# A change to a kernel

A Trainium2 kernel in raw Bass. Each change is traced through the code before it is run; then its result is given, and at the end why.

## The inputs

From the reference program:

~~~python
kernel_name = 'mk_vit_tower_d2_tok_img1024_r4_69effc'
~~~

The reference program's inputs, by name, type and shape:

~~~text
x: float32 [64, 3, 96, 96]
L0_tok_W_lin: float32 [256, 768]
L0_tok_b_lin: float32 [256]
L0_tok_class_token: float32 [1, 1, 256]
L0_tok_position_embeddings: float32 [1, 37, 256]
L0_attn_Wq: float32 [256, 256]
L0_attn_bq: float32 [256]
L0_attn_Wkv: float32 [32, 256]
L0_attn_bkv: float32 [32]
L0_attn_Wo: float32 [256, 256]
L0_attn_bo: float32 [256]
L0_ffn_proj: float32 [256, 16]
L0_ffn_C1: float32 [16, 128]
L0_ffn_Win1: float32 [257, 128]
L0_ffn_Wout1: float32 [1024, 128]
L0_ffn_C2: float32 [16, 128]
L0_ffn_Win2: float32 [1025, 128]
L0_ffn_Wout2: float32 [256, 128]
L1_attn_W_write: float32 [256, 256]
L1_attn_W_read: float32 [256, 256]
L1_attn_W_beta: float32 [2, 256]
L1_attn_decay: float32 [2]
L1_ffn_W1: float32 [8, 256, 1024]
L1_ffn_b1: float32 [8, 1024]
L1_ffn_W2: float32 [8, 1024, 256]
L1_ffn_b2: float32 [8, 256]
L1_ffn_Wr: float32 [256, 8]
L1_ffn_br: float32 [8]
~~~

## The kernel

This version passes the check below. Parts that the changes do not touch are left out, as marked.

~~~python
from contextlib import ExitStack, contextmanager
import concourse.bass as bass
from concourse import mybir
ALU = mybir.AluOpType
ACT = mybir.ActivationFunctionType
F32 = mybir.dt.float32
I32 = mybir.dt.int32
AX_X = mybir.AxisListType.X
B, TOK, D = 64, 37, 256
IPT = 3
R = IPT * TOK
NT = -(-B // IPT)
PAIRS = NT // 2
# ... lines 14 to 19 left out
H1 = 2
# ... lines 21 to 24 left out
RW = 2 * D
# ... lines 26 to 40 left out
def offsets(pack, start=0):
    at, out = 0, {}
# ... lines 43 to 46 left out
def build(nc, x_h, pack1_h, pack2_h, packc_h, w1_h, w2_h, out_h):
# ... lines 48 to 52 left out
    a_rows = nc.dram_tensor("a_rows", (H1, NT * R, TOK), F32).ap()
    x_rows = nc.dram_tensor("x_rows", (1 + NT * R, 2 * D), F32).ap()
    with ExitStack() as top:
# ... lines 56 to 63 left out
        tokens = sb("tokens", NT * RW)
# ... lines 65 to 116 left out
        def psem(name):
            phase_sems.append(nc.alloc_semaphore(name=f"p{len(blocks)}_{name}"))
            return phase_sems[-1]
        def pair(name):
            return [psem(f"{name}{j}") for j in range(2)]
# ... lines 122 to 134 left out
        def at(eng, i, shift=0, total=PAIRS):
            if isinstance(i, int):
                return (i + shift, i + shift + 1) if 0 <= i + shift < total else None
            return (eng.snap(i + shift), eng.snap(i + shift + 1))
        def run_turns(eng, turn, ahead=0, behind=0, total=PAIRS):
            for i in range(-ahead, behind + 1):
                turn(i)
            with eng.Fori(behind + 1, total - ahead) as i:
                turn(i)
            for i in range(total - ahead, total + behind):
                turn(i)
        def wait_free(eng, semaphore, n):
            if not (isinstance(n, int) and n == 0):
                eng.wait_ge(semaphore, n)
        def other_slot_free(eng, semaphores, pair_at, j, count=1):
# ... lines 150 to 161 left out
        wc = carver(work)
# ... lines 163 to 191 left out
        with phase():
# ... lines 193 to 196 left out
            powered = pair("powered")
            normed = pair("normed")
            turned = pair("turned")
            xt_ready = pair("xt_ready")
# ... lines 201 to 205 left out
            setup = psem("setup")
            pos_ready = psem("pos_ready")
            zero_ready = psem("zero_ready")
            block = enter(nc.Block())
            @block.sync
            def _(sp):
                embed_w = at1["w_q"][0]
                sp.dma_start(pack1[:, 0:embed_w], pack1_h[:, 0:embed_w]).then_inc(in_params, 16)
                def turn(i):
                    for j in range(2):
                        wait_free(sp, embedded[j], i)
                        sp.dma_start(xp[j], x_h[bass.ds(2 * i + j, 1)].rearrange("o p n -> (o p) n")).then_inc(x_in[j], 16)
# ... lines 218 to 223 left out
            def _(pe):
# ... lines 225 to 241 left out
                def turn_rows(pair_at, j):
# ... lines 243 to 245 left out
                    pe.wait_ge(normed[j], n1)
                    wait_free(pe, xt_ready[j], i)
# ... lines 248 to 250 left out
                    mm.then_inc(turned[j], 1)
                def queries_keys_values(pair_at, j):
# ... lines 253 to 255 left out
                    pe.wait_ge(xt_ready[j], n1)
# ... lines 257 to 263 left out
                    for m in range(IPT):
# ... lines 265 to 268 left out
                    for lo in (0, HP):
                        for m in range(IPT):
# ... lines 271 to 275 left out
                def turn(i):
                    last, this = at(pe, i, -1), at(pe, i)
                    embed(this, 0)
                    turn_rows(last, 1)
                    queries_keys_values(last, 0)
                    embed(this, 1)
                    turn_rows(this, 0)
                    queries_keys_values(last, 1)
                run_turns(pe, turn, behind=1)
            @block.vector
            def _(dve):
# ... lines 287 to 292 left out
                def add_and_norm(pair_at, j):
# ... lines 294 to 296 left out
                    h = tokens[0:R, bass.ds((2 * i + j) * RW, D)]
# ... lines 298 to 300 left out
                    dve.wait_ge(powered[j], n1)
                    wait_free(dve, turned[j], i)
                    norm_apply(xn[j], h, j).then_inc(normed[j], 1)
                def queries_keys_values(pair_at, j):
# ... lines 305 to 311 left out
                    nc.vector.tensor_scalar(k_rep[:, bass.ds((2 * i + j) * TOK, TOK)], bank[6 + j][0:KR, 0:TOK],
                                            p1("b_k", KR), None, ALU.add).then_inc(k_out[j], 1)
                    for lo in (0, HP):
                        rows = slice(lo, lo + TOK)
                        nc.vector.tensor_tensor(
                            v_rep[rows, bass.ds((2 * i + j) * IPT * HD, IPT * HD)].rearrange("p (m d) -> p m d", m=IPT),
                            bank[6 + j][rows, R:R + IPT * HD].rearrange("p (m d) -> p m d", m=IPT),
                            p1("b_v")[rows, :].unsqueeze(1).broadcast_to([TOK, IPT, HD]), ALU.add).then_inc(v_out[j], 1)
                def turn(i):
                    last, this = at(dve, i, -1), at(dve, i)
                    add_and_norm(this, 0)
                    queries_keys_values(last, 0)
                    add_and_norm(this, 1)
                    queries_keys_values(last, 1)
                dve.wait_ge(zero_ready, 6)
                run_turns(dve, turn, behind=1)
            @block.scalar
            def _(act):
# ... lines 330 to 332 left out
                def copy_rows(pair_at, j):
# ... lines 334 to 336 left out
                    act.wait_ge(turned[j], n1)
                    wait_free(act, kv_done[j], i)
                    nc.scalar.copy(xt[j], bank[2 + j][:, 0:2 * R]).then_inc(xt_ready[j], 1)
                def store_queries(pair_at, j):
# ... lines 341 to 344 left out
                    act.dma_start(q_rows[bass.ds((2 * i + j) * R, R), :], qn[j]).then_inc(q_stored[j], 16)
                def turn(i):
                    for part, source, arrived in ((pack2, pack2_h, in_params2), (cst[:, 128:], packc_h[:, 128:], in_cst)):
                        w = part.shape[1] // PAIRS
                        if not isinstance(i, int) or i < PAIRS:
                            act.dma_start(part[:, bass.ds(i * w, w)], source[:, bass.ds(i * w, w)]).then_inc(arrived, 16)
                    last, this = at(act, i, -1), at(act, i)
                    copy_rows(this, 0)
                    store_queries(last, 0)
                    copy_rows(this, 1)
                    store_queries(last, 1)
                run_turns(act, turn, behind=1)
            @block.gpsimd
            def _(pool):
# ... lines 359 to 365 left out
                def turn(i):
                    for j in range(2):
                        norm_power(pool, j, stats[2], powered, at(pool, i)[1])
                run_turns(pool, turn)
                pool.wait_ge(zero_ready, 6)
        with phase():
            pt = [wc(HH * R, PR) for _ in range(2)]
# ... lines 373 to 389 left out
            added = pair("added")
            stats = [pair("st"), pair("ag"), pair("ve")]
            powered = pair("powered")
            normed = pair("normed")
            turned = pair("turned")
            xt_ready = pair("xt_ready")
            x_saved = pair("x_saved")
            logits = pair("logits")
# ... lines 398 to 404 left out
            def _(sp):
                def turn(i):
                    for j in range(2):
                        wait_free(sp, q_turned[j], i)
                        sp.wait_ge(q_stored[j], 16 * i + 16)
                        load_queries(sp, i, j)
                turn(1)
                with sp.Fori(2, PAIRS) as i:
                    turn(i)
            @block.tensor
            def _(pe):
                pe.wait_ge(in_params2, 16 * PAIRS)
                w_o = p2("w_o").rearrange("p (c n) -> p c n", c=2)
                proj = p2("proj").rearrange("p (c n) -> p c n", c=2)
                def turn_queries(pair_at, j):
# ... lines 420 to 422 left out
                    pe.wait_ge(q_in[j], 16 * 2 * IPT * n1)
# ... lines 424 to 442 left out
                def turn_probs(pair_at, j):
# ... lines 444 to 447 left out
                    for half in range(2):
                        last = (o_copied, added)[half]
# ... lines 450 to 458 left out
                def mix_values(pair_at, j):
# ... lines 460 to 463 left out
                    for half in range(2):
                        pe.wait_ge(p_copied[half][j], n1)
                        for m in range(IPT):
# ... lines 467 to 481 left out
                def turn_rows(pair_at, j):
# ... lines 483 to 485 left out
                    pe.wait_ge(normed[j], n1)
# ... lines 487 to 493 left out
                    mm.then_inc(turned[j], 1)
                def gate_logits(pair_at, j):
# ... lines 496 to 498 left out
                    pe.wait_ge(xt_ready[j], n1)
# ... lines 500 to 502 left out
                    mm.then_inc(logits[j], 1)
                def turn(i):
                    last, this, following = at(pe, i, -1), at(pe, i), at(pe, i, 1)
                    scores(this, 0)
                    turn_probs(last, 1)
                    turn_queries(this, 1)
                    mix_values(last, 1)
                    turn_rows(last, 0)
                    project(last, 1)
                    gate_logits(last, 0)
                    scores(this, 1)
                    turn_probs(this, 0)
                    turn_queries(following, 0)
                    mix_values(this, 0)
                    turn_rows(last, 1)
                    project(this, 0)
                    gate_logits(last, 1)
                run_turns(pe, turn, ahead=1, behind=1)
            @block.vector
            def _(dve):
                def shift_scores(pair_at, j):
# ... lines 524 to 532 left out
                    for half in range(2):
                        sub = nc.vector.tensor_tensor(
                            by_head(prob[j][:, half * HH * HP:(half + 1) * HH * HP]), by_head(bank[half][0:R, :]),
                            small[j][:, half * HH:(half + 1) * HH].unsqueeze(2).broadcast_to([R, HH, TOK]), ALU.subtract)
# ... lines 537 to 546 left out
                def add_projection(pair_at, j):
# ... lines 548 to 550 left out
                    h = tokens[0:R, bass.ds((2 * i + j) * RW, D)]
                    dve.wait_ge(projected[j], n1)
                    dve.wait_ge(with_bo[j], n1)
                    nc.vector.tensor_tensor(h, bank[5][0:R, 0:D], hbo[j], ALU.add).then_inc(added[j], 1)
                    norm_stats(dve, h, j, stats, n1, added)
                def normalise(pair_at, j):
# ... lines 557 to 559 left out
                    dve.wait_ge(powered[j], n1)
                    wait_free(dve, turned[j], i)
                    norm_apply(xn[j], tokens[0:R, bass.ds((2 * i + j) * RW, D)], j).then_inc(normed[j], 1)
                def keep_logits(pair_at, j):
# ... lines 564 to 566 left out
                    dve.wait_ge(logits[j], n1)
                    nc.vector.tensor_copy(lg0[:, bass.ds((2 * i + j) * E0, E0)],
                                          bank[7][0:R, 2 * R:2 * R + E0]).then_inc(logits_out[j], 1)
                def turn(i):
                    last, this = at(dve, i, -1), at(dve, i)
                    shift_scores(this, 0)
                    normalise(last, 0)
                    sum_probs(this, 0)
                    add_projection(last, 1)
                    keep_logits(last, 0)
                    shift_scores(this, 1)
                    normalise(last, 1)
                    sum_probs(this, 1)
                    add_projection(this, 0)
                    keep_logits(last, 1)
                run_turns(dve, turn, behind=1)
            @block.scalar
            def _(act):
# ... lines 585 to 616 left out
                def copy_rows(pair_at, j):
# ... lines 618 to 620 left out
                    act.wait_ge(turned[j], n1)
                    wait_free(act, x_saved[j], i)
                    wait_free(act, logits[j], i)
                    nc.scalar.copy(xt[j], bank[7][:, 0:2 * R]).then_inc(xt_ready[j], 1)
                def save_rows(pair_at, j):
# ... lines 626 to 628 left out
                    act.wait_ge(xt_ready[j], n1)
                    nc.scalar.copy(x_t.rearrange("p (k n) -> p k n", k=2)[:, :, bass.ds((2 * i + j) * R, R)],
                                   xt[j].rearrange("p (k n) -> p k n", k=2)).then_inc(x_saved[j], 1)
                def turn(i):
                    last, this, following = at(act, i, -1), at(act, i), at(act, i, 1)
                    copy_probs(last, 1)
                    copy_queries(this, 1)
                    copy_output(last, 1)
                    exponentials(this, 0)
                    copy_rows(last, 0)
                    save_rows(last, 0)
                    copy_probs(this, 0)
                    copy_queries(following, 0)
                    copy_output(this, 0)
                    exponentials(this, 1)
                    copy_rows(last, 1)
                    save_rows(last, 1)
                run_turns(act, turn, ahead=1, behind=1)
            @block.gpsimd
            def _(pool):
                pool.wait_ge(in_params2, 16 * PAIRS)
                def spread_keys(pair_at, j):
# ... lines 651 to 654 left out
                    nc.gpsimd.tensor_tensor(
                        kb[j].rearrange("p (h s) -> p h s", h=2),
                        k_rep[:, bass.ds((2 * i + j) * TOK, TOK)].unsqueeze(1).broadcast_to([KR, 2, TOK]),
                        p2("mask_head", KR).unsqueeze(2).broadcast_to([KR, 2, TOK]), ALU.mult).then_inc(k_block[j], 1)
                def spread_values(pair_at, j):
# ... lines 660 to 663 left out
                    nc.gpsimd.tensor_tensor(
                        vb[j].rearrange("p (m h d) -> p m h d", m=IPT, h=2),
                        v_rep[:, bass.ds((2 * i + j) * IPT * HD, IPT * HD)].rearrange("p (m d) -> p m d", m=IPT)
                        .unsqueeze(2).broadcast_to([PR, IPT, 2, HD]),
                        p2("mask_pair", PR).unsqueeze(1).unsqueeze(3).broadcast_to([PR, IPT, 2, HD]),
                        ALU.mult).then_inc(v_block[j], 1)
                    wait_free(pool, added[j], i)
                    nc.gpsimd.tensor_tensor(hbo[j], tokens[0:R, bass.ds((2 * i + j) * RW, D)], p2("b_o", R),
                                            ALU.add).then_inc(with_bo[j], 1)
                def scale_probs(pair_at, j):
# ... lines 674 to 677 left out
                    nc.gpsimd.tensor_tensor(
                        by_head(prob[j], NH), by_head(prob[j], NH),
                        small[j][:, 2 * NH:3 * NH].unsqueeze(2).broadcast_to([R, NH, TOK]), ALU.mult).then_inc(scaled[j], 1)
                def power(pair_at, j):
                    if pair_at is not None:
                        norm_power(pool, j, stats[2], powered, pair_at[1])
                def turn(i):
                    last, this, following = at(pool, i, -1), at(pool, i), at(pool, i, 1)
                    spread_keys(this, 1)
                    spread_values(this, 0)
                    scale_probs(this, 0)
                    power(last, 1)
                    spread_keys(following, 0)
                    spread_values(this, 1)
                    scale_probs(this, 1)
                    power(this, 0)
                run_turns(pool, turn, ahead=1, behind=1)
        with phase():
            chain = psem("chain")
            var_ready = psem("var_ready")
            std_ready = psem("std_ready")
            delta_ready = psem("delta_ready")
            root_ready = psem("root_ready")
            gates_ready = psem("gates_ready")
            gates_turned = psem("gates_turned")
            decay_ready = psem("decay_ready")
            lags_ready = psem("lags_ready")
# ... lines 705 to 715 left out
            def wide(ap):
                return ap.unsqueeze(2).broadcast_to([R, NT, E0])
# ... lines 718 to 802 left out
        with phase():
            (z1_done, g1_out, z1_gated, hid_done, hid_act, z2_done, g2_out, z2_gated, y_done, y_added) = (
                psem(n) for n in ("z1_done", "g1_out", "z1_gated", "hid_done", "hid_act", "z2_done", "g2_out", "z2_gated",
                                  "y_done", "y_added"))
            stats = [pair("st"), pair("ag"), pair("ve")]
            (powered, normed, sq_done, roots, rooted, floored, inverted, k_ready, turned, t_ready, v_done, g_done,
             v_out, n_masked, n_reduced) = (
                pair(n) for n in ("powered", "normed", "sq_done", "roots", "rooted", "floored", "inverted", "k_ready",
                                  "turned", "t_ready", "v_done", "g_done", "v_out", "n_masked", "n_reduced"))
# ... lines 812 to 825 left out
            def _(sp):
                sp.dma_start(x_rows[0:1, :].rearrange("o (p d) -> (o p) d", p=2),
                             zeros[0:2, :]).then_inc(zeros_out, 16)
                sp.dma_start(a_rows[:, B * TOK:, :].rearrange("h r i -> r h i"),
# ... lines 830 to 832 left out
            def _(pe):
# ... lines 834 to 837 left out
                def gates_of(name, i, place):
                    nc.tensor.matmul(bank[place][:, 0:W], p2(name, E0), gate_t[:, bass.ds(i * W, W)], start=True, stop=True)
                def first_products(pair_at):
# ... lines 841 to 845 left out
                    for k in range(2):
                        mm = nc.tensor.matmul(bank[0][:, W:2 * W], w_in1[:, k, :], x_t[:, bass.ds(i * W + k * NT * R, W)],
# ... lines 848 to 885 left out
                def turn_rows_and_keys(pair_at, j):
# ... lines 887 to 889 left out
                    pe.wait_ge(normed[j], n1)
# ... lines 891 to 895 left out
                    mm.then_inc(turned[j], 1)
# ... lines 897 to 911 left out
                def turn(i):
                    before_last, last, this = at(pe, i, -2), at(pe, i, -1), at(pe, i)
                    second_products(last)
                    turn_rows_and_keys(before_last, 0)
                    first_products(this)
                    row_products(before_last, 0)
                    outputs(last)
                    hidden(this, range(OC // 2))
                    turn_rows_and_keys(before_last, 1)
                    hidden(this, range(OC // 2, OC))
                    row_products(before_last, 1)
                run_turns(pe, turn, behind=2)
            @block.scalar
            def _(act):
# ... lines 926 to 934 left out
                def scale_keys(pair_at, j):
# ... lines 936 to 939 left out
                    wait_free(act, turned[j], i)
# ... lines 941 to 944 left out
                def keep_values(pair_at, j):
# ... lines 946 to 949 left out
                    nc.scalar.copy(tokens[0:R, bass.ds((2 * i + j) * RW + D, D)], bank[6][0:R, 0:D])
                    nc.scalar.copy(beta[:, bass.ds((2 * i + j) * H1, H1)], bank[6][0:R, D:D + H1]).then_inc(v_out[j], 1)
                def copy_rows_and_keys(pair_at, j):
# ... lines 953 to 955 left out
                    act.wait_ge(turned[j], n1)
                    wait_free(act, g_done[j], i)
                    nc.scalar.copy(xk[j], bank[5][:, 0:4 * R]).then_inc(t_ready[j], 1)
                def turn(i):
                    before_last, last, this = at(act, i, -2), at(act, i, -1), at(act, i)
                    copy_rows_and_keys(before_last, 0)
                    scale_keys(before_last, 1)
                    keep_values(before_last, 0)
                    activate(this, range(HB // 2))
                    copy_rows_and_keys(before_last, 1)
                    activate(this, range(HB // 2, HB))
                    scale_keys(last, 0)
                    keep_values(before_last, 1)
                run_turns(act, turn, behind=2)
                for j in range(2):
                    act.wait_ge(v_out[j], PAIRS)
                nc.scalar.activation(beta, beta, ACT.Sigmoid)
            @block.vector
            def _(dve):
# ... lines 975 to 996 left out
                def add_outputs(pair_at):
# ... lines 998 to 1001 left out
                    h = tokens[0:R, bass.ds(i * 2 * RW, 2 * RW)].rearrange("p (j n) -> p j n", j=2)[:, :, 0:D]
# ... lines 1003 to 1006 left out
                def row(pair_at, j):
                    return tokens[0:R, bass.ds((2 * pair_at[0] + j) * RW, D)]
                def normalise(pair_at, j):
# ... lines 1010 to 1013 left out
                    dve.wait_ge(powered[j], n1)
                    wait_free(dve, turned[j], i)
                    norm_apply(xn[j], row(pair_at, j), j).then_inc(normed[j], 1)
# ... lines 1017 to 1032 left out
                def decay_products(pair_at, j):
# ... lines 1034 to 1037 left out
                    nc.vector.tensor_tensor(attn_t[:, bass.ds((2 * i + j) * H1 * R, H1 * R)], bank[7][0:R, 0:H1 * R],
# ... lines 1039 to 1041 left out
                    nc.vector.tensor_reduce(
                        nk[:, bass.ds((2 * i + j) * H1 * TOK, H1 * TOK)].rearrange("p (h t) -> p h t", h=H1),
                        nf[j].rearrange("p (h m t) -> p h t m", h=H1, m=IPT), AX_X, ALU.add).then_inc(n_reduced[j], 1)
                def turn(i):
                    before_last, last, this = at(dve, i, -2), at(dve, i, -1), at(dve, i)
                    normalise(before_last, 1)
                    gate_second(last)
                    key_squares(before_last, 1)
                    gate_first(this)
                    key_inverses(before_last, 1)
                    decay_products(before_last, 0)
                    add_outputs(last)
                    normalise(last, 0)
                    key_squares(last, 0)
                    key_inverses(last, 0)
                    decay_products(before_last, 1)
                run_turns(dve, turn, behind=2)
            @block.gpsimd
            def _(pool):
                def prepare_keys(pair_at, j):
# ... lines 1062 to 1064 left out
                    norm_power(pool, j, stats[2], powered, n1)
                    pool.wait_ge(normed[j], n1)
# ... lines 1067 to 1069 left out
                    h = tokens[0:R, bass.ds((2 * i + j) * RW, D)]
                    nc.gpsimd.tensor_tensor(h, h, xn[j], ALU.add).then_inc(rows_free[j], 1)
                def turn(i):
                    before_last, last = at(pool, i, -2), at(pool, i, -1)
                    prepare_keys(before_last, 1)
                    prepare_keys(last, 0)
                run_turns(pool, turn, behind=2)
        with phase():
            n_scaled = psem("n_scaled")
            n_stored = psem("n_stored")
            beta_masked = psem("beta_masked")
            n_in = psem("n_in")
            chain = pair("chain")
            zeroed = psem("zeroed")
            solved = psem("solved")
            a_stored = psem("a_stored")
# ... lines 1086 to 1090 left out
            def _(pool):
                nc.gpsimd.tensor_tensor(beta_img.rearrange("p (a m) -> p a m", m=IPT),
                                        beta.unsqueeze(2).broadcast_to([R, NT * H1, IPT]),
                                        c("mask_img", R).unsqueeze(1).broadcast_to([R, NT * H1, IPT]),
# ... lines 1095 to 1097 left out
            def _(sp):
# ... lines 1099 to 1106 left out
                sp.dma_start(arena_w2[:, 0:W2S // 2], w2_h[:, 0:W2S // 2]).then_inc(w2a_in, 16)
                sp.wait_ge(beta_masked, 1)
                sp.dma_start(arena_w1[:, :], w1_h).then_inc(w1_in, 16)
                sp.wait_ge(solved, 1)
                for h in range(H1):
                    sp.dma_start(systems(a_rows, h),
                                 sys_x[h * B:(h + 1) * B, :]).then_inc(a_stored, 16)
                sp.wait_ge(a_stored, 16 * H1)
            @block.vector
            def _(dve):
                for h in range(H1):
                    rows = nk.rearrange("p (t h j) -> p t h j", t=NT, h=H1)[:, :, h, :]
                    nc.vector.tensor_tensor(rows, rows, beta.rearrange("p (t h) -> p t h", t=NT)[:, :, h:h + 1]
                                            .broadcast_to([R, NT, TOK]), ALU.mult).then_inc(n_scaled, 1)
                x = sys_x.rearrange("p (c i) -> p c i", c=TOK)
                n = sys_n.rearrange("p (i j) -> p i j", i=TOK)
                nc.vector.memset(sys_x, 0.0).then_inc(zeroed, 1)
                dve.wait_ge(zeroed, 1)
                nc.vector.memset(sys_x[:, 0:TOK * TOK:TOK + 1], 1.0).then_inc(zeroed, 1)
                dve.wait_ge(zeroed, 2)
                dve.wait_ge(n_in, 16 * H1)
                last_cut = 0
                steps = [0, 0]
                for i in range(1, TOK):
                    cut = CUTS[i]
                    if cut != last_cut and steps[0]:
                        dve.wait_ge(chain[0], steps[0])
                        if steps[1]:
                            dve.wait_ge(chain[1], steps[1])
                        last_cut = cut
                    parts = [(0, 0, cut), (1, cut, i)] if cut < i else [(0, 0, i)]
                    products = []
                    for which, c0, c1 in parts:
                        w = prod[which][:, 0:(c1 - c0) * (i - c0)].rearrange("p (c j) -> p c j", c=c1 - c0)
                        products.append(w)
                        if steps[which]:
                            dve.wait_ge(chain[which], steps[which])
                        nc.vector.tensor_tensor(w, x[:, c0:c1, c0:i],
                                                n[:, i, c0:i].unsqueeze(1).broadcast_to([128, c1 - c0, i - c0]),
                                                ALU.mult).then_inc(chain[which], 1)
                        steps[which] += 1
                    for (which, c0, c1), w in zip(parts, products):
                        dve.wait_ge(chain[which], steps[which])
                        nc.vector.tensor_reduce(x[:, c0:c1, i], w, AX_X, ALU.add).then_inc(chain[which], 1)
                        steps[which] += 1
                for which in range(2):
                    dve.wait_ge(chain[which], steps[which])
# ... lines 1154 to 1164 stand in the diff
            xn = [wc(D, R) for _ in range(2)]
# ... lines 1166 to 1197 stand in the diff
            def _(pool):
                pool.wait_ge(in_cst, 16 * PAIRS)
                pool.wait_ge(setup, 2)
                def spread_inverses(pair_at, j):
# ... lines 1202 to 1212 stand in the diff
                    if pair_at is not None:
                        norm_power(pool, j, stats[2], powered, pair_at[1])
                def turn(i):
                    last, this, following = at(pool, i, -1), at(pool, i), at(pool, i, 1)
                    power(last, 1)
# ... lines 1218 to 1224 stand in the diff
                w_r = c("w_r").rearrange("p (c n) -> p c n", c=2)
                def solve_values(pair_at, j):
                    if pair_at is None:
                        return
                    i, n1 = pair_at
                    pe.wait_ge(a_block[j], n1)
                    wait_free(pe, vn_out[j], i)
                    for h in range(H1):
                        mm = nc.tensor.matmul(bank[j][0:R, h * 128:(h + 1) * 128], ab[j][:, h * R:(h + 1) * R],
                                              tokens[0:R, bass.ds((2 * i + j) * RW + D + h * 128, 128)], start=True, stop=True)
                    mm.then_inc(vn_done[j], 1)
                def attend(pair_at, j):
                    if pair_at is None:
                        return
                    i, n1 = pair_at
                    pe.wait_ge(vn_out[j], n1)
                    wait_free(pe, o_out[j], i)
                    for h in range(H1):
                        mm = nc.tensor.matmul(bank[2 + j][:, h * R:(h + 1) * R], vn[j][:, h * 128:(h + 1) * 128],
                                              attn_t[:, bass.ds(((2 * i + j) * H1 + h) * R, R)], start=True, stop=True)
                    mm.then_inc(o_done[j], 1)
                def read_out(pair_at, j):
                    if pair_at is None:
                        return
                    i, n1 = pair_at
                    pe.wait_ge(o_out[j], n1)
                    wait_free(pe, added[j], i)
                    for k in range(2):
                        mm = nc.tensor.matmul(bank[4 + j][0:R, 0:D], ot[j][:, k * R:(k + 1) * R], w_read[:, k, :],
                                              start=(k == 0), stop=(k == 1))
                    mm.then_inc(r_done[j], 1)
                def turn_rows(pair_at, j):
                    if pair_at is None:
                        return
                    i, n1 = pair_at
                    pe.wait_ge(normed[j], n1)
                    wait_free(pe, logits_out[j], i)
                    for k in range(2):
                        mm = nc.tensor.transpose(bank[6 + j][:, k * R:(k + 1) * R], xn[j][:, k * 128:(k + 1) * 128],
                                                 ident[0:R, 0:R])
                    mm.then_inc(turned[j], 1)
                def router_logits(pair_at, j):
                    if pair_at is None:
                        return
                    i, n1 = pair_at
                    pe.wait_ge(xt_ready[j], n1)
# ... lines 1271 to 1273 left out
                    mm.then_inc(logits[j], 1)
                def turn(i):
                    before_last, last, this = at(pe, i, -2), at(pe, i, -1), at(pe, i)
                    solve_values(this, 0)
                    read_out(last, 1)
                    turn_rows(before_last, 1)
                    attend(this, 0)
                    router_logits(before_last, 1)
                    solve_values(this, 1)
                    read_out(this, 0)
                    turn_rows(last, 0)
                    attend(this, 1)
                    router_logits(last, 0)
                run_turns(pe, turn, behind=2)
            @block.scalar
            def _(act):
                def copy_values(pair_at, j):
# ... lines 1291 to 1293 left out
                    act.wait_ge(vn_done[j], n1)
                    wait_free(act, o_done[j], i)
                    nc.scalar.copy(vn[j], bank[j][0:R, 0:D]).then_inc(vn_out[j], 1)
                def copy_output(pair_at, j):
# ... lines 1298 to 1300 left out
                    act.wait_ge(o_done[j], n1)
                    wait_free(act, r_done[j], i)
                    nc.scalar.copy(ot[j], bank[2 + j][:, 0:H1 * R]).then_inc(o_out[j], 1)
                def copy_rows(pair_at, j):
# ... lines 1305 to 1307 left out
                    act.wait_ge(turned[j], n1)
                    wait_free(act, logits[j], i)
                    nc.scalar.copy(xt[j], bank[6 + j][:, 0:2 * R]).then_inc(xt_ready[j], 1)
                def keep_rows(pair_at, j):
# ... lines 1312 to 1314 left out
                    act.wait_ge(normed[j], n1)
                    nc.scalar.copy(tokens[0:R, bass.ds((2 * i + j) * RW + D, D)], xn[j]).then_inc(x_kept[j], 1)
                def turn(i):
                    before_last, last, this = at(act, i, -2), at(act, i, -1), at(act, i)
                    copy_values(this, 0)
                    copy_rows(before_last, 1)
                    copy_output(this, 0)
                    keep_rows(last, 0)
                    copy_values(this, 1)
                    copy_rows(last, 0)
                    copy_output(this, 1)
                    keep_rows(last, 1)
                run_turns(act, turn, behind=2)
            @block.vector
            def _(dve):
                for j in range(2):
                    nc.vector.memset(ve[j][:, 2:3], -0.5).then_inc(setup, 1)
                def add_and_norm(pair_at, j):
# ... lines 1333 to 1335 left out
                    h = tokens[0:R, bass.ds((2 * i + j) * RW, D)]
                    dve.wait_ge(r_done[j], n1)
                    nc.vector.tensor_tensor(h, h, bank[4 + j][0:R, 0:D], ALU.add).then_inc(added[j], 1)
                    norm_stats(dve, h, j, stats, n1, added)
                    dve.wait_ge(powered[j], n1)
                    wait_free(dve, turned[j], i)
                    wait_free(dve, x_kept[j], i)
                    norm_apply(xn[j], h, j).then_inc(normed[j], 1)
                def keep_logits(pair_at, j):
# ... lines 1345 to 1347 left out
                    dve.wait_ge(logits[j], n1)
                    nc.vector.tensor_tensor(lgr[:, bass.ds((2 * i + j) * NE, NE)], bank[6 + j][0:R, 2 * R:2 * R + NE],
                                            c("b_r", R), ALU.add).then_inc(logits_out[j], 1)
                def turn(i):
                    before_last, last, this = at(dve, i, -2), at(dve, i, -1), at(dve, i)
                    add_and_norm(last, 1)
                    keep_logits(before_last, 1)
                    add_and_norm(this, 0)
                    keep_logits(last, 0)
                run_turns(dve, turn, behind=2)
        with phase():
            chain = psem("chain")
            shifted_s = psem("shifted")
            exp_done = psem("exp_done")
            hot_ready = psem("hot_ready")
            counted = psem("counted")
            lanes_ready = psem("lanes_ready")
            placed = psem("placed")
# ... lines 1366 to 1369 left out
            tc = carver(tokens)
# ... lines 1371 to 1390 left out
                nc.tensor.matmul(bank[0][0:R, 0:NG], c("before", R), one_hot, start=True, stop=True)
# ... lines 1392 to 1398 left out
            def _(dve):
# ... lines 1400 to 1406 left out
                tt(by_tile(dl), by_tile(lgr), m1.unsqueeze(2).broadcast_to([R, NT, NE]), ALU.subtract).then_inc(shifted_s, 1)
# ... lines 1408 to 1412 left out
                tt(by_tile(one_hot), by_tile(tmp), valid.unsqueeze(2).broadcast_to([R, NT, NE]), ALU.mult).then_inc(hot_ready, 1)
# ... lines 1414 to 1424 left out
                link(tt(cmp_t.rearrange("p (e k) -> p e k", e=NE), total.broadcast_to([R, NE, MT]),
                        c("starts", R).unsqueeze(1).broadcast_to([R, NE, MT]), ALU.is_gt))
# ... lines 1427 to 1430 left out
                link(tt(cte.rearrange("p (e t) -> p e t", e=NE), cte.rearrange("p (e t) -> p e t", e=NE),
                        off_e.unsqueeze(2).broadcast_to([R, NE, NT]), ALU.add))
# ... lines 1433 to 1436 left out
                link(tt(reach, m1.unsqueeze(2).broadcast_to([R, NT, ST - 1]),
                        c("tile_end", R).unsqueeze(1).broadcast_to([R, NT, ST - 1]), ALU.is_ge))
# ... lines 1439 to 1441 left out
                link(tt(in_tile, upper.unsqueeze(2).broadcast_to([R, NT, ST]),
                        c("tile_no", R).unsqueeze(1).broadcast_to([R, NT, ST]), ALU.is_equal))
                by_mark = marks.rearrange("p (t w s) -> p t w s", t=NT, w=2)
                for which, value in enumerate((row_no, gate)):
                    tt(by_mark[:, :, which, :], in_tile, value.unsqueeze(2).broadcast_to([R, NT, ST]), ALU.mult)
                for t in range(0, NT, 4):
                    n = min(4, NT - t)
                    tt(lane_hot[:, t * 128:(t + n) * 128].rearrange("p (t k) -> p t k", t=n),
                       lower[:, t:t + n].unsqueeze(2).broadcast_to([R, n, 128]),
                       c("lane", R).unsqueeze(1).broadcast_to([R, n, 128]), ALU.is_equal).then_inc(lanes_ready, 1)
                link(tt(past.rearrange("p (s e) -> p s e", s=ST), upto_e.unsqueeze(1).broadcast_to([R, ST, NE]),
                        c("tile_no", R).unsqueeze(2).broadcast_to([R, ST, NE]), ALU.is_le))
# ... lines 1454 to 1459 left out
        with phase():
            (biased, x_turned, xt_ready, h_done, h_out, h_act, y_done, y_out, y_stored) = (
                pair(n) for n in ("biased", "x_turned", "xt_ready", "h_done", "h_out", "h_act", "y_done", "y_out",
                                  "y_stored"))
            XB = 4
            x_in = [psem(f"x_in{b}") for b in range(XB)]
            h_turned = [pair(f"h_turned{f}_") for f in range(2)]
            SP = ST // 2
            wc = carver(work)
            xg = [tokens[:, b * 2 * D:(b + 1) * 2 * D] for b in range(XB)]
            yb = [tokens[:, 2 * XB * D + j * D:2 * XB * D + (j + 1) * D] for j in range(2)]
            xgt = [wc(D) for _ in range(2)]
            hp = [wc(FF) for _ in range(2)]
            ht = [wc(FF) for _ in range(2)]
            yo = [wc(D) for _ in range(2)]
            block = enter(nc.Block())
            def expert_of(eng, pair_at, j):
                if pair_at is None:
                    return None
                return eng.value_load(expert_i[0:1, bass.ds(2 * pair_at[0] + j, 1)], min_val=0, max_val=NE - 1)
            def each_turn(turn, ahead=0, behind=0):
                for i in range(-ahead, SP + behind):
                    turn(i)
            @block.gpsimd
            def _(pool):
                def gather_rows(tile):
# ... lines 1486 to 1489 left out
                    pool.indirect_dma_start(xg[tile % XB], None, x_rows,
                                            bass.IndirectOffsetOnAxis(ap=row_i[:, tile:tile + 1], axis=0)
                                            ).then_inc(x_in[tile % XB], 16)
                def send_outputs(i, j):
                    other_slot_free(pool, y_stored, (i, i + 1), j, 16)
                    pool.wait_ge(y_out[j], i + 1)
                    pool.indirect_dma_start(out_h, bass.IndirectOffsetOnAxis(ap=row_i[:, 2 * i + j:2 * i + j + 1], axis=0),
# ... lines 1497 to 1506 left out
            def _(pe):
# ... lines 1508 to 1510 left out
                def turn_tokens(pair_at, j):
# ... lines 1512 to 1516 left out
                    other_slot_free(pe, xt_ready, pair_at, j)
# ... lines 1518 to 1521 left out
                def hidden(pair_at, j, expert):
# ... lines 1523 to 1525 left out
                    pe.wait_ge(xt_ready[j], n1)
                    wait_free(pe, h_out[j], i * 2)
                    for f in range(2):
                        for k in range(2):
                            mm = nc.tensor.matmul(bank[2 * j + f][:, :], xgt[j][:, k * 128:(k + 1) * 128],
                                                  arena_w1[:, bass.ds(expert * (2 * FF) + (k * FF + f * 512), 512)],
# ... lines 1532 to 1544 left out
                def outputs(pair_at, j, expert):
# ... lines 1546 to 1549 left out
                    for g in range(FC):
                        pe.wait_ge(h_act[j], i * FC + g + 1)
                        mm = nc.tensor.matmul(bank[7][:, 0:D], ht[j][:, g * 128:(g + 1) * 128],
                                              arena_w2[:, bass.ds(expert * (FC * D) + g * D, D)],
                                              start=(g == 0), stop=(g == FC - 1))
                    mm.then_inc(y_done[j], 1)
                def turn(i):
                    last, this, following = at(pe, i, -1, SP), at(pe, i, 0, SP), at(pe, i, 1, SP)
                    last_expert = expert_of(pe, last, 1)
                    experts = [expert_of(pe, this, j) for j in range(2)]
                    hidden(this, 0, experts[0])
                    turn_tokens(this, 1)
                    outputs(last, 1, last_expert)
                    turn_hidden(this, 0)
                    hidden(this, 1, experts[1])
                    turn_tokens(following, 0)
                    outputs(this, 0, experts[0])
                    turn_hidden(this, 1)
                each_turn(turn, ahead=1, behind=1)
            @block.vector
            def _(dve):
                def copy_tokens(pair_at, j):
# ... lines 1572 to 1576 left out
                    nc.vector.tensor_copy(xgt[j], bank[6][:, 0:D]).then_inc(xt_ready[j], 1)
# ... lines 1578 to 1585 left out
                def add_bias(pair_at, j, expert):
# ... lines 1587 to 1590 left out
                    nc.vector.tensor_tensor(yb[j], bank[7][:, 0:D],
                                            cst[:, bass.ds(expert * D + atc["b2"][0], D)], ALU.add).then_inc(biased[j], 1)
# ... lines 1593 to 1598 left out
                def turn(i):
                    last, this, following = at(dve, i, -1, SP), at(dve, i, 0, SP), at(dve, i, 1, SP)
                    last_expert, expert = expert_of(dve, last, 1), expert_of(dve, this, 0)
                    copy_hidden(this, 0)
                    copy_tokens(this, 1)
                    add_bias(last, 1, last_expert)
                    copy_hidden(this, 1)
                    copy_tokens(following, 0)
                    add_bias(this, 0, expert)
                each_turn(turn, ahead=1, behind=1)
            @block.scalar
            def _(act):
                def activate(pair_at, j, expert):
                    i, n1 = pair_at
                    wait_free(act, y_done[j], i)
                    for f in range(2):
                        act.wait_ge(h_turned[f][j], n1)
                        for k in range(4):
                            g = 4 * f + k
                            nc.scalar.activation(ht[j][:, g * 128:(g + 1) * 128], bank[4 + f][:, k * 128:(k + 1) * 128],
                                                 ACT.Gelu, bias=cst[:, bass.ds(expert * FC + (atc["b1"][0] + g), 1)]
                                                 ).then_inc(h_act[j], 1)
                def turn(i):
                    this = at(act, i, 0, SP)
                    for j in range(2):
                        activate(this, j, expert_of(act, this, j))
                each_turn(turn)
def lay_out(inp):
# ... lines 1627 to 1630 left out
    def rows(v, n=R):
        return np.broadcast_to(np.asarray(v).reshape(1, -1), (n, v.size))
    patches = f["x"].reshape(B, 3, 6, 16, 6, 16).transpose(0, 2, 4, 1, 3, 5).reshape(B, TOK - 1, FP)
    padded = np.zeros((NT * IPT, TOK, FP), np.float32)
    padded[:B, 1:] = patches
    x_h = np.ascontiguousarray(padded.reshape(NT, IPT, TOK, PC, 128).transpose(0, 4, 3, 1, 2).reshape(NT, 128, -1))
    p = {}
    p["w_lin"] = chunks(f["L0_tok_W_lin"].T, PC)
    p["pos"] = np.tile(f["L0_tok_position_embeddings"][0], (IPT, 1))
    add = np.concatenate([f["L0_tok_class_token"][0], rows(f["L0_tok_b_lin"], TOK - 1)], 0)
    p["pos_add"] = np.tile(add, (IPT, 1))
# ... lines 1642 to 1645 left out
    p["b_k"] = np.tile(bkv[:HD], 2 * IPT)[:, None]
# ... lines 1647 to 1678 left out
    p["mask_img"] = img[:, None] == np.arange(IPT)
# ... lines 1680 to 1688 left out
    def packed(pack, start=0):
        at, n = offsets(pack, start)
        out = np.zeros((128, n), np.float32)
        for name, (a, w) in at.items():
# ... lines 1693 to 1709 left out
~~~

## The check

Each version is built for the chip and then run in the instruction-level simulator with its race detector on. The run must end, and the outputs must be finite and agree with the reference within bounds. A version can fail by a data race, a semaphore race, a deadlock, NaN or inf, wrong values, a read of memory that it has not written, or a refusal by the build. The simulator fills memory that was never written with NaN and refuses most reads of bytes that still belong to an earlier tile.

## Change 1, to the kernel above

~~~diff
--- before.py
+++ after.py
@@ -1154,11 +1154,12 @@
                 nc.vector.engine_nop().then_inc(solved, 1)
         with phase():
             stats = [pair("st"), pair("ag"), pair("ve")]
-            (a_in, a_block, vn_done, vn_out, o_done, o_out, r_done, added, powered, normed, turned, xt_ready, logits,
+            (a_block, vn_done, vn_out, o_done, o_out, r_done, added, powered, normed, turned, xt_ready, logits,
              logits_out, x_kept) = (
-                pair(n) for n in ("a_in", "a_block", "vn_done", "vn_out", "o_done", "o_out", "r_done", "added",
+                pair(n) for n in ("a_block", "vn_done", "vn_out", "o_done", "o_out", "r_done", "added",
                                       "powered", "normed", "turned", "xt_ready", "logits", "logits_out", "x_kept"))
             x_stored = pair("x_stored")
+            a_in = [psem(f"a_in{t}") for t in range(NT)]
             setup = psem("setup")
             wc = carver(work)
             lgr = wc(NT * NE, R)
@@ -1166,32 +1167,23 @@
             xt = [wc(2 * R) for _ in range(2)]
             st = [wc(8, R) for _ in range(2)]
             ve = [wc(4, R) for _ in range(2)]
-            ac = [wc(H1 * TOK, R) for _ in range(2)]
+            ac = wc(NT * H1 * TOK, R)
             ab = [wc(H1 * R, R) for _ in range(2)]
             vn = [wc(D, R) for _ in range(2)]
             ot = [wc(H1 * R) for _ in range(2)]
             block = enter(nc.Block())
             @block.sync
             def _(sp):
-                def load_inverses(pair_at, j):
-                    if pair_at is None:
-                        return
-                    i, n1 = pair_at
-                    wait_free(sp, a_block[j], i)
-                    sp.dma_start(ac[j].rearrange("p (h t) -> p h t", h=H1),
-                                 a_rows[:, bass.ds((2 * i + j) * R, R), :].rearrange("h r t -> r h t")).then_inc(a_in[j], 16)
-                def store_rows(pair_at, j):
-                    if pair_at is None:
-                        return
-                    i, n1 = pair_at
-                    sp.wait_ge(x_kept[j], n1)
-                    sp.dma_start(x_rows[bass.ds((2 * i + j) * R + 1, R), :],
-                                 tokens[0:R, bass.ds((2 * i + j) * RW, RW)]).then_inc(x_stored[j], 16)
-                def turn(i):
+                for t in range(NT):
+                    sp.dma_start(ac[:, t * H1 * TOK:(t + 1) * H1 * TOK].rearrange("p (h t) -> p h t", h=H1),
+                                 a_rows[:, t * R:(t + 1) * R, :].rearrange("h r t -> r h t")).then_inc(a_in[t], 16)
+                def store_rows(i, j):
+                    sp.wait_ge(x_kept[j], i + 1)
+                    sp.dma_start(x_rows[(2 * i + j) * R + 1:(2 * i + j + 1) * R + 1, :],
+                                 tokens[0:R, (2 * i + j) * RW:(2 * i + j + 1) * RW]).then_inc(x_stored[j], 16)
+                for i in range(PAIRS):
                     for j in range(2):
-                        load_inverses(at(sp, i), j)
-                        store_rows(at(sp, i, -3), j)
-                run_turns(sp, turn, behind=3)
+                        store_rows(i, j)
                 for j in range(2):
                     sp.wait_ge(x_stored[j], 16 * PAIRS)
             @block.gpsimd
@@ -1202,11 +1194,11 @@
                     if pair_at is None:
                         return
                     i, n1 = pair_at
-                    pool.wait_ge(a_in[j], 16 * n1)
+                    pool.wait_ge(a_in[2 * i + j], 16)
                     wait_free(pool, vn_done[j], i)
                     nc.gpsimd.tensor_tensor(
                         ab[j].rearrange("p (h m t) -> p h m t", h=H1, m=IPT),
-                        ac[j].rearrange("p (h t) -> p h t", h=H1).unsqueeze(2).broadcast_to([R, H1, IPT, TOK]),
+                        ac[:, bass.ds((2 * i + j) * H1 * TOK, H1 * TOK)].rearrange("p (h t) -> p h t", h=H1).unsqueeze(2).broadcast_to([R, H1, IPT, TOK]),
                         beta_img[:, bass.ds((2 * i + j) * H1 * IPT, H1 * IPT)].rearrange("p (h m) -> p h m", h=H1)
                         .unsqueeze(3).broadcast_to([R, H1, IPT, TOK]), ALU.mult).then_inc(a_block[j], 1)
                 def power(pair_at, j):
@@ -1218,7 +1210,8 @@
                     spread_inverses(following, 0)
                     power(this, 0)
                     spread_inverses(following, 1)
-                run_turns(pool, turn, ahead=1, behind=1)
+                for i in range(-1, PAIRS + 1):
+                    turn(i)
             @block.tensor
             def _(pe):
                 w_read = c("w_read").rearrange("p (c n) -> p c n", c=2)
~~~

### Trace

1. The diff in order.
   - Semaphores: `a_in` leaves the tuple of pairs and becomes `[psem(f"a_in{t}") for t in range(NT)]`.
   - Buffers: `ac` goes from two tiles of H1·TOK floats to one of NT·H1·TOK; `ab`, `vn` and `ot` move up in `work`.
   - Sync queue: the looped load with its `a_block` wait becomes NT loads issued up front. `store_rows` becomes an unrolled loop, and the lag of three turns goes.
   - Pool: the wait becomes `a_in[2 * i + j]` at 16, and the operand becomes a slice of `ac`.
   - Pool loop: `run_turns` becomes `range(-1, PAIRS + 1)`.

2. Constants: B=64 and IPT=3 give R=111, NT=22 and PAIRS=11, with H1=2 and TOK=37. One tile of inverses is 74 floats, and `ac` is now 22·74 = 1628 floats (6512 bytes) against 148 (592 bytes).

3. Does the tuple still unpack? The names run `a_block, vn_done, vn_out, o_done, o_out, r_done, added, powered, normed, turned, xt_ready, logits, logits_out, x_kept`, which is 14. The strings are the same 14 in the same order. Each name gets its own pair, so this closes.

4. Does `work` hold the larger phase? In floats this phase carves `lgr` 22·NE, `xn` 512, `xt` 444, `st` 16, `ve` 8, `ac` 1628, `ab` 444, `vn` 512 and `ot` 444. That is 4008 + 22·NE. The expert phase carves the same `work` with `xgt` 512, `hp` 2·FF, `ht` 2·FF and `yo` 512. FF follows from the weight index `k * FF + f * 512` with two `f`, and from `g = 4 * f + k` over eight 128-column blocks: 1024. So that phase takes 512 + 2048 + 2048 + 512 = 5120 floats. NE would have to exceed 50 for the new sum to pass 5120. Expert weights of 2·FF plus FC·D floats for each expert are 16 KiB a partition, and the Trainium skill gives about 208 KiB usable, so NE stays near 12 at most. The phase ends near 4272 floats, 3392 bytes below 5120. The space closes.

5. Could the shifted tiles land on bytes a weight load is still filling? `arena_w1` and the lower half of `arena_w2` are loaded in the previous phase and may still be arriving. The expert phase uses both arenas together with the first 5120 floats of `work`, so they are disjoint from that range, and the new extent lies inside it.

6. Semaphore budget: `a_in` grows from 2 to 22, so this phase prints 22 + 6 + 28 + 2 + 1 = 59. The Trainium skill gives 256 per NeuronCore. `psem` appends to a per-phase list, `phase_sems`, and names each by phase; the lines that use the list at a phase's end are left out. If every phase's semaphores stayed allocated for the whole kernel, the printed and hidden names might sum close to 256. Nothing printed shows that, and a list kept per phase points to release. This remains a small residual doubt.

7. Load shapes: for t=0 the destination is `ac[:, 0:74]` viewed as [111, 2, 37] and the source `a_rows[:, 0:111, :]` viewed as r h t, also [111, 2, 37]. For t=11 they are columns 814:888 and rows 1221:1332. For t=21 they are columns 1554:1628 and rows 2331:2442, where NT·R = 2442. All are within bounds, and all of `ac` is written.

8. Are the rows of `a_rows` written before these loads? The previous phase's Sync ends with `sp.wait_ge(a_stored, 16 * H1)`, and the padding rows are stored from zeros two phases earlier. The old load of t=0 also ran unconditionally, since `wait_free` skips integer 0. The later loads now issue as early as that one did, and the full a_stored count on the same queue covers all real rows. The Trainium skill says data has landed at the full increment, so DRAM order closes. The wait for `zeros_out` is in left-out lines that the change does not touch.

9. Removed wait `wait_free(sp, a_block[j], i)`: it guarded refilling a two-slot `ac`. Each t now has its own 74 columns, written once, so there is no reuse to guard.

10. Pool trips. i=-1: `last` and `this` are None, `following` is (0,1), so `spread_inverses` for j=0 and j=1 waits `a_in[0]` and `a_in[1]` at 16. i=4: `following` is (5,6), the waits are `a_in[10]` and `a_in[11]`, and the slices start at 740 and 814, matching loads t=10 and 11. i=9: `following` is (10,11), semaphores 20 and 21, the last slice ending at 1628. i=10 and i=11 have `following` None, and `power(last, 1)` serves pair 10 at i=11. Every index is a Python int, as the list lookup requires, because `at` returns integers for an integer `i`. The old sequence was range(-1,2), Fori(2,10), range(10,12), which covers the same turns -1 to 11.

11. Can 16 on one `a_in` be reached by another load? Each semaphore gets exactly one DMA of 16, so the hazard the Trainium skill describes for two DMAs in flight on one semaphore is absent here. Each of the 22 is also waited on in full before Pool finishes.

12. `ab` reuse keeps `wait_free(pool, vn_done[j], i)`. PE increments `vn_done[j]` once per pair after its last read, so pair 1 writes `ab[j]` only after `vn_done[j]` reaches 1. Operand legality: `ac`, `beta_img` and `ab` are all SBUF, and the broadcast view remains [R, H1, IPT, TOK] on Pool.

13. Stores without the lag: is the row complete? `x_kept[j] >= i+1` follows ScalarE's copy, which waited on `normed[j]`; VectorE raised that after its add into `h` and the norm chain. Both halves of the tile's 512 columns are therefore final. i=0 stores rows 1:112, i=5 j=0 stores rows 1111:1222, and i=10 j=1 stores rows 2332:2443 of 2443 rows. The column slices end at 22·512 = 11264.

14. Does anything write `tokens` after its store starts? `add_and_norm` and `keep_rows` touch a tile once in this phase. The final `x_stored` wait is 16·11 = 176 per j, exactly the eleven increments, so later phases cannot reuse `tokens` early.

15. Deadlock: Sync issues 22 loads with no wait, then its stores wait only on `x_kept`. ScalarE raises that without needing `x_stored`. The queue order `x_kept[0]`, `x_kept[1]`, next pair matches `keep_rows(last, 0)`, `keep_rows(last, 1)`. Pool's first wait needs only a load already issued. No cycle forms.

16. Weighing: the riskiest new access is Pool's read of an `ac` slice with no slot recycling, closed by `pool.wait_ge(a_in[2 * i + j], 16)` on a semaphore with a single producer. The remaining doubt is the semaphore total of step 6, which is only possible. The forecast is a pass.

Verdict before the run: it passes the check (chance of passing: 91 in 100).

### Result

The version passed the check. It also gave the right result on a Trainium2 chip.

## Why change 1 passed

A near version failed with a semaphore race:

~~~text
SemaphoreRace: Pool (I-3434) waits for semaphore $119 p6_a_in0 >= 16, which can be met by SP (I-3361) (incremented it to 16) and also by SP (I-3365) (incremented it to 48): on hardware the wait may pass after either.
~~~

From that version to this one:

~~~diff
--- before.py
+++ after.py
@@ -1155,9 +1155,10 @@
         with phase():
             stats = [pair("st"), pair("ag"), pair("ve")]
-            (a_in, a_block, vn_done, vn_out, o_done, o_out, r_done, added, powered, normed, turned, xt_ready, logits,
+            (a_block, vn_done, vn_out, o_done, o_out, r_done, added, powered, normed, turned, xt_ready, logits,
              logits_out, x_kept) = (
-                pair(n) for n in ("a_in", "a_block", "vn_done", "vn_out", "o_done", "o_out", "r_done", "added",
+                pair(n) for n in ("a_block", "vn_done", "vn_out", "o_done", "o_out", "r_done", "added",
                                       "powered", "normed", "turned", "xt_ready", "logits", "logits_out", "x_kept"))
             x_stored = pair("x_stored")
+            a_in = [psem(f"a_in{t}") for t in range(NT)]
             setup = psem("setup")
             wc = carver(work)
@@ -1176,5 +1177,5 @@
                 for t in range(NT):
                     sp.dma_start(ac[:, t * H1 * TOK:(t + 1) * H1 * TOK].rearrange("p (h t) -> p h t", h=H1),
-                                 a_rows[:, t * R:(t + 1) * R, :].rearrange("h r t -> r h t")).then_inc(a_in[t % 2], 16)
+                                 a_rows[:, t * R:(t + 1) * R, :].rearrange("h r t -> r h t")).then_inc(a_in[t], 16)
                 def store_rows(i, j):
                     sp.wait_ge(x_kept[j], i + 1)
@@ -1194,5 +1195,5 @@
                         return
                     i, n1 = pair_at
-                    pool.wait_ge(a_in[j], 16 * n1)
+                    pool.wait_ge(a_in[2 * i + j], 16)
                     wait_free(pool, vn_done[j], i)
                     nc.gpsimd.tensor_tensor(
@@ -1210,5 +1211,6 @@
                     power(this, 0)
                     spread_inverses(following, 1)
-                run_turns(pool, turn, ahead=1, behind=1)
+                for i in range(-1, PAIRS + 1):
+                    turn(i)
             @block.tensor
             def _(pe):
~~~

The place most likely to break is the arrival signal for `ac`. Sync issues all NT loads with no wait between them, so many are in flight together. The line that keeps this right is `.then_inc(a_in[t], 16)`, matched by `pool.wait_ge(a_in[2 * i + j], 16)`: each semaphore has one load, so 16 can only mean that load.

The near version issued the same loads but counted them on `a_in[t % 2]`, with Pool waiting `a_in[j]` at `16 * n1`. The message shows the result: Pool (I-3434) waits for `p6_a_in0 >= 16`, which SP (I-3361) meets, but SP (I-3365), which brings it to 48, can meet it too. Even tiles share `a_in0`, so 16 and 48 are the first and third; likely tiles 0 and 4.

The rule stands in the message and in the Trainium skill's DMA page: engines finish independently, so two DMAs in flight on one semaphore can fill a count before the first has landed. In the kernel before the change, `wait_free(sp, a_block[j], i)` held back the next load on that semaphore until Pool had consumed the last. Dropping that wait is safe here because every tile has its own columns and semaphore; the unrolled Pool loop supplies the integer index for the list.

The trace in hindsight. The forecast was right. Step 11 decided it: "Each semaphore gets exactly one DMA of 16", which is exactly what the near version lacked. Step 9 is incomplete rather than false: it credits the removed `a_block` wait with slot reuse only, though that wait also kept the two-semaphore count unambiguous; step 11 supplies this.

Recounted: 22 tiles, 74 floats each, 1628 in all, 14 names, 59 semaphores, last store row 2442 inside 2443, final count 176. 

Step 4 rested on an estimate of NE, and step 6 on left-out lines about releasing `phase_sems`. The pass settles both for the build: space and semaphores sufficed. Step 8 left the `zeros_out` wait to unseen lines; the simulator run raised no fault there. The reported chip run gave the right result too.

To carry over. When a change removes the wait that kept DMAs on one semaphore apart and issues them together, check that each load still awaited singly has its own semaphore, and that the consumer's wait names that load's semaphore at its full 16.
